# A change to a kernel

A Trainium2 kernel in Tile for eight cores. Each change is traced through the code before it is run; then its result is given, and at the end why.

## The inputs

From the reference program:

~~~python
kernel_name = 'mk_early_fusion_d1_tok_img1024_r4_6d58b0'
~~~

The reference program's inputs, by name, type and shape, before any split over the cores:

~~~text
x: bfloat16 [64, 3, 96, 96]
txt: bfloat16 [64, 32, 256]
L0_tok_W: bfloat16 [256, 768]
L0_tok_b: bfloat16 [256]
L0_tok_cls_token: bfloat16 [1, 1, 256]
L0_tok_pos_embedding: bfloat16 [1, 37, 256]
L0_attn_Wqkv: bfloat16 [256, 768]
L0_attn_bqkv: bfloat16 [768]
L0_attn_Wout: bfloat16 [256, 256]
L0_attn_bout: bfloat16 [256]
L0_ffn_wg: bfloat16 [256, 8]
L0_ffn_w1: bfloat16 [8, 256, 1024]
L0_ffn_b1: bfloat16 [8, 1024]
L0_ffn_w2: bfloat16 [8, 1024, 256]
L0_ffn_b2: bfloat16 [8, 256]
~~~

## The kernel

This version passes the check below. Parts that the changes do not touch are left out, as marked.

~~~python
from itertools import islice
import concourse.bass as bass
import concourse.tile as tile
from concourse import mybir
from concourse.libnrt import TRN2_NUM_CORES_PER_NODE, PhysicalAddress, get_dma_mask_from_physical, logical_to_physical_core_id
from concourse.masks import make_identity
from concourse.kernels.custom_comms.mesh import tile_mesh_allgather_device
F32 = mybir.dt.float32
BF = mybir.dt.bfloat16
U32 = mybir.dt.uint32
ALU = mybir.AluOpType
ACTF = mybir.ActivationFunctionType
AX = mybir.AxisListType
NT = 552
NTP = 640
E = 8
C = 192
CA = 128
CB = C - CA
CAP = 1104.0
GROUPS = [list(range(8))]
NP = [128, 128, 108, 108, 80]
OFF = [0, 128, 256, 364, 472]
def input_shard_spec():
    s = (("core_a", "core_b", "hbm"), None, None)
    return {"x": s + (None,), "txt": s}
def kernel(tc, ins, outs):
# ... lines 28 to 33 left out
    with tc.sbuf_pool(name="const", bufs=1) as cp, tc.sbuf_pool(name="sb", bufs=1) as sb, \
            tc.tile_pool(name="dr", bufs=1, space=bass.MemoryType.DRAM) as dr, \
# ... lines 36 to 38 left out
        ET = mybir.EngineType
        ms = tc.manual_schedule(engines={ET.PE, ET.Activation, ET.DVE, ET.Pool})
        ms.__enter__()
        xs = [ea.tile([96, 768], BF, name=f"xs{c}") for c in range(3)]
        for c, eng in enumerate((nc.sync, nc.scalar, nc.sync)):
            eng.dma_start(out=xs[c][:], in_=x[:, c].rearrange("b (r s) w -> b r (s w)", s=8))
        Wn = ea.tile([128, 2, 768], BF, name="Wn")
        for c, eng in enumerate((nc.scalar, nc.sync)):
            eng.dma_start(out=Wn[:, c], in_=ins["L0_tok_W"][c * 128:c * 128 + 128, :])
        wg = sb.tile([128, 2, 8], BF, name="wg")
        V = ea.tile([40, 256], BF, name="V")
        nc.scalar.dma_start(out=V[0:37], in_=ins["L0_tok_pos_embedding"][0])
        T = ea.tile([128, 2, 256], BF, name="T")
# ... lines 52 to 55 left out
        Wqkv = ea.tile([128, 2, 768], BF, name="Wqkv")
# ... lines 57 to 59 left out
        bkv = ea.tile([1, 512], BF, name="bkv")
        nc.sync.dma_start(out=bkv[:], in_=bqkv[:, 256:768])
        Vb = ea.tile([33, 256], BF, name="Vb")
        nc.sync.dma_start(out=Vb[32:33], in_=bqkv[:, 0:256])
        nc.sync.dma_start(out=Vb[0:32], in_=ins["L0_ffn_b1"].rearrange("e (j d) -> (e j) d", j=4))
        boutB = ea.tile([128, 256], BF, name="boutB")
        nc.sync.dma_start(out=boutB[:], in_=ins["L0_attn_bout"][:].partition_broadcast(128))
        Wout = ea.tile([128, 2, 256], BF, name="Wout")
        nc.sync.dma_start(out=Wout[:], in_=ins["L0_attn_Wout"].rearrange("(c p) e -> p c e", p=128))
        b2 = sb.tile([128, E, 256], BF, name="b2")
        b2s = sb.tile([128, E // 2, 256], BF, name="b2s")
        w1 = [sb.tile([128, 2, 1024], BF, name=f"w1_{e}") for e in range(E)]
        w2 = [sb.tile([128, 8, 256], BF, name=f"w2_{e}") for e in range(E)]
# ... lines 73 to 81 left out
        def iota(ap, pattern, base, mult=0):
            gp.iota(ap, pattern=pattern, base=base, channel_multiplier=mult, allow_small_or_imprecise_dtypes=True)
        ones = cp.tile([128, 512], BF, name="ones")
        nc.vector.memset(ones[:], 1.0)
        S = ea.tile([39, 3, 128], BF, name="S")
        nc.vector.memset(S[:], 0.0)
        eps = cp.tile([128, 1], F32, name="eps")
        nc.vector.memset(eps[:], 1e-5)
        avgb = cp.tile([128, 128], BF, name="avgb")
        nc.vector.memset(avgb[:], 1.0 / 256)
        onesf = cp.tile([1, 128], F32, name="onesf")
        nc.vector.memset(onesf[:], 1.0)
        ident = cp.tile([128, 128], BF, name="ident")
        make_identity(nc, ident[:])
        origc = cp.tile([128, 5], F32, name="origc")
        pv = cp.tile([128, 4], F32, name="pv")
# ... lines 98 to 113 left out
        iota69 = cp.tile([128, 8], F32, name="iota69")
        iota(iota69[:], [[69, 8]], 0)
        def pick(ap, pattern, base):
            gp.affine_select(out=ap, in_=ap, pattern=pattern, compare_op=ALU.not_equal, fill=1.0, base=base,
                             channel_multiplier=1)
# ... lines 119 to 124 left out
        sel = cp.tile([128, 5, 8], F32, name="sel")
        sel2 = cp.tile([128, 5, 8], F32, name="sel2")
        def image_select():
            nc.vector.tensor_tensor(out=sel[:], in0=origc[:].unsqueeze(2).to_broadcast([128, 5, 8]),
                                    in1=iota69[:].unsqueeze(1).to_broadcast([128, 5, 8]), op=ALU.subtract)
            nc.vector.tensor_scalar(out=sel2[:], in0=sel[:], scalar1=69.0, scalar2=None, op0=ALU.is_lt)
            nc.vector.scalar_tensor_tensor(out=sel[:], in0=sel[:], scalar=0.0, in1=sel2[:], op0=ALU.is_ge, op1=ALU.mult)
        origr = cp.tile([128, 5, 128], F32, name="origr")
        L = cp.tile([128, 5, NTP], BF, name="L")
        U = cp.tile([128, 128], BF, name="U")
        iotaC = cp.tile([128, C], BF, name="iotaC")
        iota8 = cp.tile([128, 8], F32, name="iota8")
        iotap = cp.tile([128, 2], F32, name="iotap")
        rmask = cp.tile([128, 8, 8], F32, name="rmask")
        def routing_consts():
            gp.affine_select(out=U[:], in_=ones[:, 0:128], pattern=[[1, 128]], compare_op=ALU.is_gt, fill=0.0,
                             base=0, channel_multiplier=-1)
            iota(iotaC[:], [[1, C]], 0)
            iota(iota8[:], [[1, 8]], 0)
            for p0, p1, col, base in ((0, 128, 0, 0), (0, 64, 1, CA), (64, 128, 1, CA)):
                iota(iotap[p0:p1, col:col + 1], [[0, 1]], base, 1)
            gp.memset(rmask[:], 1.0)
            gp.affine_select(out=rmask[:], in_=rmask[:], pattern=[[1, 8], [-1, 8]], compare_op=ALU.is_gt,
                             fill=0.0, base=0, channel_multiplier=0)
        def origins():
            gp.memset(origr[:], 2000.0)
            iota(origr[:, 0:2, :].rearrange("p t (b n) -> p (t b) n", b=4), [[69, 8], [1, 32]], 37)
            for j, nb in enumerate((3, 3, 2)):
                iota(origr[:, 2 + j, 0:36 * nb].rearrange("p (b n) -> p b n", b=nb), [[69, nb], [1, 36]], 1 + 207 * j)
            iota(origr[:, 4, 72:80], [[69, 8]], 0)
        def build_L(tiles):
            for i in tiles:
                gp.tensor_scalar(out=L[:, i], in0=origr[:].rearrange("p j q -> p (j q)"), scalar1=origc[:, i:i + 1],
                                 scalar2=None, op0=ALU.is_gt)
        xq = ea.tile([96, 3, 6, 8, 16], BF, name="xq")
        xT = ea.tile([128, 3, 2, 344], BF, name="xT")
        gp.memset(xT[:, :, :, 288:344], 0.0)
        Wt = ea.tile([128, 6, 256], BF, name="Wt")
        VT = sb.tile([128, 2, 33], F32, name="VT")
        wgf = ea.tile([128, 2, 9], F32, name="wgf")
        nc.vector.memset(wgf[:, :, 8:9], 1.0 / 256)
        whl = ea.tile([128, 2, 18], BF, name="whl")
        Vt = ea.tile([128, 2, 40], BF, name="Vt")
        TT = ea.tile([128, 2, 2, 128], BF, name="TT")
        WoT = ea.tile([128, 2, 256], BF, name="WoT")
        Wg = ea.tile([128, 2, 9], BF, name="Wg")
        graw = ea.tile([128, 8, 18], F32, name="graw")
        gsum = ea.tile([128, 8, 9], F32, name="gsum")
        Wwhl = ea.tile([128, 6, 18], BF, name="Wwhl")
        Vwhl = ea.tile([39, 18], BF, name="Vwhl")
        Hs = ea.tile([128, 5, 9], F32, name="Hs")
        xnT = ea.tile([128, 2, NTP], BF, name="xnT")
        hres = ea.tile([128, 5, 256], F32, name="hres")
        kvw = ea.tile([128, 5, 256], BF, name="kvw")
        kn = sb.tile([128, 5], F32, name="kn")
        selrk = sb.tile([128, 5, 8], BF, name="selrk")
        qb = ea.tile([128, 2, NTP], BF, name="qb")
        sqq = ea.tile([128, 2, NTP], BF, name="sqq")
        qk = ea.tile([128, 2, NTP], BF, name="qk")
        nc.vector.memset(qk[:, :, 256:NTP], 0.0)
        h2 = sb.tile([128, 5, 256], F32, name="h2")
        tm = sb.tile([128, 5, 256], BF, name="tm")
        wk_cm = tc.sbuf_pool(name="wk", bufs=5)
        wk = wk_cm.__enter__()
        def rsqrt(out_, in_, bias=None):
            nc.scalar.activation(out=out_, in_=in_, func=ACTF.Ln, **({} if bias is None else {"bias": bias}))
            nc.scalar.activation(out=out_, in_=out_, func=ACTF.Exp, scale=-0.5)
        with tc.psum_pool(name="ps", bufs=8) as pp:
            def ps(shape, dt, nm):
                return pp.tile(shape, dt, name=nm, tag="ps")
            def warm(k):
                w = ps([128, 512], F32, "warm")
                for _ in range(k):
                    nc.tensor.matmul(w[:], lhsT=ones[:, 0:128], rhs=ones[:], start=True, stop=True)
            def x_transpose(c, eng):
                xps = ps([128, 6, 96], BF, "xps")
                for w in range(6):
                    nc.tensor.transpose(xps[:, w, :], xq[:, c, w].rearrange("r s q -> r (s q)"), ident[0:96, 0:96])
                eng(out=xT[:, c, :, 0:288].rearrange("p s (r w) -> p s r w", w=6), in_=xps[:].rearrange("p w (r s) -> p s r w", s=2))
            def w_transpose(c, h, eng):
                wps = ps([128, 3, 128], BF, "wps")
                for q in range(3):
                    nc.tensor.transpose(wps[:, q, :], Wn[:, c, (3 * h + q) * 128:(3 * h + q) * 128 + 128], ident[:])
                eng(out=Wt[:, 3 * h:3 * h + 3, c * 128:c * 128 + 128], in_=wps[:])
            hsrc = {0: T[:, 0, :], 1: T[:, 1, :]}
            st, mv, xn, kvp, qps = {}, {}, {}, {}, {}
            rsd = sb.tile([128, 5], F32, name="rsd")
            mvs = sb.tile([128, 5, 2], F32, name="mvs")
            nshift = sb.tile([128, 5], F32, name="nshift")
            def patches(j):
                hps = ps([128, 256], F32, "hps")
                nc.tensor.matmul(hps[:], lhsT=S[:, j, :], rhs=V[0:39], start=True, stop=False, skip_group_check=True)
                for q in range(6):
                    nc.tensor.matmul(hps[:], lhsT=xT[:, q // 2, q % 2, 108 * j:108 * j + 128], rhs=Wt[:, q, :],
                                     start=False, stop=(q == 5), skip_group_check=True)
                hsrc[2 + j] = hps[:]
            def ln_stats(i):
                st = wk.tile([128, 6], F32, name="st")
                nc.vector.bn_stats(out=st[:], in_=hsrc[i])
                mv[i] = mvs[:, i]
                nc.vector.bn_aggr(out=mv[i], in_=st[:])
            def ln_rs(i):
                rsqrt(rsd[:, i:i + 1], mv[i][:, 1:2], eps[:])
            def ln_xn(i):
                xn[i] = wk.tile([128, 256], BF, name="xn")
                nc.vector.tensor_scalar(out=xn[i][:], in0=hsrc[i], scalar1=mv[i][:, 0:1], scalar2=rsd[:, i:i + 1],
                                        op0=ALU.subtract, op1=ALU.mult)
            def ln_transpose(i, eng):
                tps = ps([128, 2, 128], BF, "tps")
                for c in range(2):
                    nc.tensor.transpose(tps[:, c, :], xn[i][:, c * 128:c * 128 + 128], ident[:])
                eng(out=xnT[:, :, i * 128:i * 128 + 128], in_=tps[:])
            def residual(i):
                nc.vector.tensor_tensor(out=hres[:, i], in0=hsrc[i], in1=boutB[:], op=ALU.add)
            def kv_pe(i):
                kvp[i] = ps([128, 512], F32, "kvp")
                nc.tensor.matmul(kvp[i][:], lhsT=ones[0:1, 0:128], rhs=bkv[:], start=True, stop=False)
                for c in range(2):
                    nc.tensor.matmul(kvp[i][:], lhsT=xnT[:, c, i * 128:i * 128 + 128], rhs=Wqkv[:, c, 256:768],
                                     start=False, stop=(c == 1))
            def kv_post(i):
                ks = wk.tile([128, 256], BF, name="ks")
                scopy(out=ks[:], in_=kvp[i][:, 0:256])
                junk = wk.tile([128, 256], BF, name="junk")
                nc.scalar.activation(out=junk[:], in_=ks[:], func=ACTF.Square, accum_out=kn[:, i:i + 1])
                nc.vector.tensor_tensor(out=kvw[:, i], in0=ks[:], in1=kvp[i][:, 256:512], op=ALU.mult)
            def rk(i0, i1, root=True):
                if root:
                    rsqrt(kn[:, i0:i1], kn[:, i0:i1])
                nc.vector.tensor_tensor(out=selrk[:, i0:i1], in0=sel[:, i0:i1],
                                        in1=kn[:, i0:i1].unsqueeze(2).to_broadcast([128, i1 - i0, 8]), op=ALU.mult)
            def q_pe(t0, t1):
                for m in range(2):
                    qps[m] = ps([128, t1 - t0], F32, "qps")
                    for c in range(2):
                        nc.tensor.matmul(qps[m][:], lhsT=Wqkv[:, c, m * 128:m * 128 + 128], rhs=xnT[:, c, t0:t1],
                                         start=(c == 0), stop=(c == 1))
            def q_post(t0, t1):
                nc.vector.tensor_scalar(out=qb[:, 0, t0:t1], in0=qps[0][:], scalar1=VT[:, 0, 32:33], scalar2=None, op0=ALU.add)
                nc.scalar.activation(out=qb[:, 1, t0:t1], in_=qps[1][:], func=ACTF.Identity, bias=VT[:, 1, 32:33])
                for m in range(2):
                    if t0:
                        nc.scalar.activation(out=sqq[:, 1 - m, t0:t1], in_=qb[:, 1 - m, t0:t1], func=ACTF.Square)
                    else:
                        nc.vector.tensor_tensor(out=sqq[:, m, t0:t1], in0=qb[:, m, t0:t1], in1=qb[:, m, t0:t1], op=ALU.mult)
            def halves(eng, out_, in_):
                eng.tensor_copy(out=out_[:, ..., 0:9], in_=in_)
                eng.tensor_tensor(out=out_[:, ..., 9:18], in0=in_, in1=out_[:, ..., 0:9], op=ALU.subtract)
            def gate_centre():
                gps = ps([128, 8], F32, "gps")
                for c in range(2):
                    nc.tensor.matmul(gps[:], lhsT=avgb[:], rhs=wg[:, c], start=(c == 0), stop=(c == 1))
                nc.vector.tensor_tensor(out=wgf[:, :, 0:8], in0=wg[:], in1=gps[:].unsqueeze(1).to_broadcast([128, 2, 8]), op=ALU.subtract)
                halves(nc.vector, whl, wgf[:])
            def gate_transposes():
                vtp = ps([128, 2, 40], BF, "vtp")
                ttp = ps([128, 2, 2, 128], BF, "ttp")
                for c in range(2):
                    nc.tensor.transpose(vtp[:, c], V[:, c * 128:c * 128 + 128], ident[0:40, 0:40])
                for c in range(2):
                    for t in range(2):
                        nc.tensor.transpose(ttp[:, c, t], T[:, t, c * 128:c * 128 + 128], ident[:])
                yield
                scopy(out=Vt[:], in_=vtp[:])
                scopy(out=TT[:], in_=ttp[:])
                yield
            def gate_weights():
                gw = ps([128, 8, 18], F32, "gw")
                def g(out_, lhs, c, first=False):
                    nc.tensor.matmul(out_, lhsT=lhs, rhs=whl[:, c], start=first, stop=(c == 1), skip_group_check=True)
                for q in range(6):
                    for c in range(2):
# ... lines 297 to 299 left out
                for c in range(2):
                    g(gw[0:39, 7], Vt[:, c, 0:39], c)
                yield
                parts = ((slice(0, 128), slice(0, 7)), (slice(0, 39), slice(7, 8)))
                for p, k in parts:
                    vcopy(out=graw[p, k], in_=gw[p, k])
                yield
                for p, k in parts:
                    gp.tensor_tensor(out=gsum[p, k], in0=graw[p, k, 0:9], in1=graw[p, k, 9:18], op=ALU.add)
                halves(gp, Wwhl, gsum[:, 0:6])
                halves(gp, Vwhl, gsum[0:39, 7])
                yield
            def wout_transposes():
                wotp = ps([128, 2, 256], BF, "wotp")
                for c in range(2):
                    for m in range(2):
                        nc.tensor.transpose(wotp[:, c, m * 128:m * 128 + 128], Wout[:, m, c * 128:c * 128 + 128], ident[:])
                yield
                vcopy(out=WoT[:], in_=wotp[:])
                yield
            def wout_gate():
                w2p = ps([128, 2, 9], F32, "w2p")
                for m in range(2):
                    for c in range(2):
                        for h in range(2):
                            nc.tensor.matmul(w2p[:, m], lhsT=WoT[:, c, m * 128:m * 128 + 128], rhs=whl[:, c, 9 * h:9 * h + 9],
                                             start=(m == 0 and c == 0 and h == 0), stop=(c == 1 and h == 1), skip_group_check=True)
                vcopy(out=Wg[:], in_=w2p[:])
# ... lines 328 to 382 left out
            gws = gate_weights()
            next(gws)
            ln_xn(3)
            ln_stats(4)
            ln_rs(4)
            residual(2)
            kv_pe(1)
            ln_transpose(3, scopy)
            ln_xn(4)
            next(gws)
            next(gws)
            routing_consts()
            kv_post(0)
            residual(3)
            kv_pe(2)
            ln_transpose(4, scopy)
            wots = wout_transposes()
            next(wots)
            next(wots)
            residual(4)
            kv_post(1)
            vcopy(out=VT[:], in_=vps[:, :, 0:33])
            nc.vector.tensor_scalar(out=nshift[:], in0=mvs[:, :, 0], scalar1=-1.0, scalar2=None, op0=ALU.mult)
            rk(0, 2)
            q_pe(0, 256)
            kv_post(2)
            kv_pe(3)
            wout_gate()
            kv_pe(4)
            kv_post(3)
            q_post(0, 256)
            q_pe(256, 640)
            kv_post(4)
            rsqrt(kn[:, 2:5], kn[:, 2:5])
            Hps = gate_residual()
            q_post(256, 640)
            rk(2, 5, False)
            warm(1)
            kvT = ps([128, 2, 8], F32, "kvT")
            for c in range(2):
                for i in range(5):
                    nc.tensor.matmul(kvT[:, c, :], lhsT=kvw[0:NP[i], i, c * 128:c * 128 + 128], rhs=selrk[0:NP[i], i],
                                     start=(i == 0 and c == 0), stop=(i == 4), skip_group_check=True)
            kvs = sb.tile([128, 2, 8], BF, name="kvs")
            vcopy(out=kvs[:], in_=kvT[:])
            def times_kv(eng, c, t0, b0, nb, n):
                f = lambda a: a[:, c, t0:t0 + nb * n].rearrange("p (b n) -> p b n", b=nb)
                eng.tensor_tensor(out=f(qk), in0=f(qb), in1=kvs[:, c, b0:b0 + nb].unsqueeze(2).to_broadcast([128, nb, n]), op=ALU.mult)
            for t0, b0, nb, n in ((0, 0, 8, 32), (256, 0, 3, 36), (384, 3, 3, 36), (512, 6, 2, 36), (584, 0, 8, 1)):
                for c in range(2):
                    times_kv(gp if t0 and c else nc.vector, c, t0, b0, nb, n)
            nc.vector.tensor_tensor(out=Hs[:], in0=Hps[:, :, 0:9], in1=gsum[:, 6:7].to_broadcast([128, 5, 9]), op=ALU.add)
            warm(2)
            qnp = ps([128, 5], F32, "qnp")
            for j in range(5):
                for c in range(2):
                    nc.tensor.matmul(qnp[:, j:j + 1], lhsT=sqq[:, c, j * 128:j * 128 + 128], rhs=ones[:, 0:1],
                                     start=(j == 0 and c == 0), stop=(c == 1), skip_group_check=True)
            rq = sb.tile([128, 5], F32, name="rq")
            rsqrt(rq[:], qnp[:])
            ops_ = {}
            lgp = ps([128, 5, 9], F32, "lgp")
            for i in range(5):
                ops_[i] = ps([128, 256], F32, "ops_")
                for c in range(2):
                    nc.tensor.matmul(ops_[i][:], lhsT=qk[:, c, i * 128:i * 128 + 128], rhs=Wout[:, c, :], start=(c == 0), stop=(c == 1))
                for c in range(2):
                    nc.tensor.matmul(lgp[:, i], lhsT=qk[:, c, i * 128:i * 128 + 128], rhs=Wg[:, c], start=(i == 0 and c == 0),
                                     stop=(c == 1), skip_group_check=True)
            warm(8)
            var = sb.tile([128, 5], F32, name="var")
            rs2 = sb.tile([128, 5], F32, name="rs2")
            def second(i):
                nc.vector.scalar_tensor_tensor(out=h2[:, i], in0=ops_[i][:], scalar=rq[:, i:i + 1], in1=hres[:, i], op0=ALU.mult, op1=ALU.add)
                junk = wk.tile([128, 256], BF, name="junk")
                nc.scalar.activation(out=junk[:], in_=h2[:, i], func=ACTF.Square, bias=nshift[:, i:i + 1], accum_out=var[:, i:i + 1])
            lg9 = sb.tile([128, 5, 9], F32, name="lg9")
            second(0)
            nc.vector.tensor_tensor(out=Hs[:], in0=Hps[:, :, 9:18], in1=Hs[:], op=ALU.add)
            second(1)
            second(2)
            nc.vector.tensor_tensor(out=lg9[:], in0=lgp[:], in1=rq[:].unsqueeze(2).to_broadcast([128, 5, 9]), op=ALU.mult)
            second(3)
            nc.vector.tensor_tensor(out=lg9[:], in0=lg9[:], in1=Hs[:], op=ALU.add)
            second(4)
            mx = sb.tile([128, 5, 8], F32, name="mx")
            ix = sb.tile([128, 5, 8], U32, name="ix")
            for i in range(5):
                nc.vector.max(out=mx[:, i, :], in_=lg9[:, i, 0:8])
            dm = sb.tile([128, 5], F32, name="dm")
            nc.vector.tensor_tensor(out=dm[:], in0=lg9[:, :, 8], in1=nshift[:], op=ALU.add)
            for i in range(5):
                nc.vector.max_index(out=ix[:, i, :], in_max=mx[:, i, :], in_values=lg9[:, i, 0:8])
            nc.vector.tensor_tensor(out=dm[:], in0=dm[:], in1=dm[:], op=ALU.mult)
            nmean = sb.tile([128, 5], F32, name="nmean")
            nc.vector.tensor_scalar(out=nmean[:], in0=lg9[:, :, 8], scalar1=-1.0, scalar2=None, op0=ALU.mult)
            M = sb.tile([128, 5, 2, 8], BF, name="M")
            nc.vector.tensor_tensor(out=M[:], in0=iota8[:].unsqueeze(1).unsqueeze(1).to_broadcast([128, 5, 2, 8]),
                                    in1=ix[:, :, 0:2].unsqueeze(3).to_broadcast([128, 5, 2, 8]), op=ALU.is_equal)
            nc.vector.scalar_tensor_tensor(out=var[:], in0=var[:], scalar=1.0 / 256, in1=dm[:], op0=ALU.mult, op1=ALU.subtract)
            rsqrt(rs2[:], var[:], eps[:])
            Ms = sb.tile([128, 5, 8], BF, name="Ms")
            nc.vector.tensor_tensor(out=Ms[:], in0=M[:, :, 0], in1=M[:, :, 1], op=ALU.add)
            rps = ps([128, 5, 8], F32, "rps")
            for i in range(5):
                nc.tensor.matmul(rps[:, i, :], lhsT=U[:], rhs=Ms[:, i], start=(i == 0), stop=(i == 0), skip_group_check=True)
            for i in range(4):
                for j in range(i + 1, 5):
                    nc.tensor.matmul(rps[:, j, :], lhsT=ones[0:NP[i], 0:128], rhs=Ms[0:NP[i], i], start=False, stop=(i == j - 1), skip_group_check=True)
            Mf = M[:].rearrange("p i k e -> p i (k e)")
            cps = ps([128, 16], F32, "cps")
            for i in range(5):
                nc.tensor.matmul(cps[:], lhsT=ones[0:NP[i], 0:128], rhs=Mf[0:NP[i], i], start=(i == 0), stop=(i == 4))
            warm(4)
            big = sb.tile([128, 5, 8], F32, name="big")
            nc.vector.tensor_scalar(out=big[:], in0=Ms[:], scalar1=-1000.0, scalar2=1000.0, op0=ALU.mult, op1=ALU.add)
            nm = sb.tile([128, 5], F32, name="nm")
            nc.vector.tensor_tensor(out=nm[:], in0=nmean[:], in1=rs2[:], op=ALU.mult)
            def normed(eng, i):
                eng.tensor_scalar(out=tm[:, i], in0=h2[:, i], scalar1=nmean[:, i:i + 1], scalar2=rs2[:, i:i + 1], op0=ALU.add, op1=ALU.mult)
            build_L((4,))
            normed(gp, 2)
            normed(gp, 1)
            normed(nc.vector, 0)
            for i in range(3, 5):
                nc.scalar.activation(out=tm[:, i], in_=h2[:, i], func=ACTF.Identity, scale=rs2[:, i:i + 1], bias=nm[:, i:i + 1])
            dl = sb.tile([128, 5, 8], F32, name="dl")
            nc.vector.tensor_tensor(out=dl[:], in0=mx[:], in1=mx[:, :, 0:1].to_broadcast([128, 5, 8]), op=ALU.subtract)
            sp = sb.tile([128, 5, 8], F32, name="sp")
            nc.vector.tensor_tensor(out=sp[:], in0=rps[:], in1=big[:], op=ALU.add)
            nc.vector.tensor_tensor(out=dl[:], in0=dl[:], in1=rs2[:].unsqueeze(2).to_broadcast([128, 5, 8]), op=ALU.mult)
            mine = sb.tile([1, 16], F32, name="mine")
            nc.scalar.copy(out=mine[:], in_=cps[0:1])
            every = sb.tile([1, 8, 16], F32, name="every")
            tile_mesh_allgather_device(tc, every[:], mine[:], "R p f -> S p R f", replica_groups=GROUPS)
            sp_b = sb.tile([128, 5, 8], BF, name="sp_b")
            nc.scalar.copy(out=sp_b[:], in_=sp[:])
            ex = sb.tile([128, 5, 8], F32, name="ex")
            nc.scalar.activation(out=ex[:], in_=dl[:], func=ACTF.Exp)
            first_gelu = sb.tile([1, 1], F32, name="first_gelu")
            nc.scalar.activation(out=first_gelu[:], in_=ex[0:1, 0, 0:1], func=ACTF.Gelu)
            Pe = {}
            def build_P(e):
                Pe[e] = pPool.tile([128, 5, C], BF, name="P")
                for i in range(5):
                    nc.vector.tensor_scalar(out=Pe[e][:, i, :], in0=iotaC[:], scalar1=sp[:, i, e:e + 1], scalar2=None, op0=ALU.is_equal)
            build_P(0)
        wk_cm.__exit__(None, None, None)
        ea_cm.__exit__(None, None, None)
        with tc.psum_pool(name="ps2", bufs=1) as pp, tc.psum_pool(name="ps3", bufs=2) as pq, \
                tc.sbuf_pool(name="ff", bufs=2) as ff, tc.sbuf_pool(name="hP", bufs=4) as hP, \
                tc.sbuf_pool(name="tP", bufs=1) as tP, \
                tc.sbuf_pool(name="fin", bufs=1) as fin:
            def misc(shape):
                return pp.tile(shape, F32, name="misc", tag="misc")
            accs = [pp.tile([128, 2, 256], F32, name=f"acc{b}") for b in range(3)]
            def acc(j, n=128):
                return accs[j % 3][0:n, j // 3, :]
            rows = [128, 128, 128, 128, 40]
            spans = [((0, 4), (37, 69), 0, 0), ((4, 8), (37, 69), 1, 0), ((0, 3), (1, 37), 2, 0), ((3, 6), (1, 37), 3, 0),
                     ((6, 8), (1, 37), 4, 0), ((0, 8), (0, 1), 4, 72)]
            hg = fin.tile([128, 5, 256], F32, name="hg")
            def residual_in_order():
                hd = dr.tile([NT, 256], F32, name="hd")
                hv = hd[:].rearrange("(b t) d -> b t d", b=8)
                for (b0, b1), (t0, t1), i, p in spans:
                    nc.sync.dma_start(out=hv[b0:b1, t0:t1], in_=h2[p:p + (b1 - b0) * (t1 - t0), i])
                nc.sync.dma_start(out=hg[:, 0:4], in_=hd[0:512].rearrange("(i p) d -> p i d", p=128))
                nc.sync.dma_start(out=hg[0:40, 4], in_=hd[512:NT])
            def in_order(out_, lo, hi):
                ov = out_[:, 0:NT].rearrange("p (b t) -> p b t", b=8)
                for eng, o, i, b in ((vcopy, ov[:, :, 37:69], lo[:, 0:256], 8), (vcopy, ov[:, 0:3, 1:37], lo[:, 256:364], 3),
                                     (scopy, ov[:, 3:8, 1:37], hi[:, 0:180], 5), (scopy, ov[:, :, 0:1], hi[:, 180:188], 8)):
                    eng(out=o, in_=i.rearrange("p (b t) -> p b t", b=b))
            rank = sb.tile([128, 5, 2, 8], F32, name="rank")
            build_P(1)
            xg, hTs, yA, yC, PA, PC = {}, {}, {}, {}, {}, {}
            def mm(*a, **k):
                return lambda: nc.tensor.matmul(*a, **k)
            def gather(e):
                xps = pp.tile([128, 2, C], F32, name="xps")
                xg[e] = ff.tile([128, 2, C], BF, name="xg")
                for c in range(2):
                    for i in range(5):
                        yield mm(xps[:, c, :], lhsT=tm[0:NP[i], i, c * 128:c * 128 + 128], rhs=Pe[e][0:NP[i], i, :],
                                 start=(i == 0), stop=(i == 4))
                yield lambda: nc.vector.tensor_copy(out=xg[e][:], in_=xps[:])
            def layer1(e, hc):
                if hc == 0:
                    hTs[e] = hP.tile([128, 8, C], BF, name="hT")
                hps = pq.tile([128, C], F32, name="hps")
                for c in range(2):
                    nc.tensor.matmul(hps[:], lhsT=w1[e][:, c, hc * 128:hc * 128 + 128], rhs=xg[e][:, c, :],
                                     start=(c == 0), stop=(c == 1))
                r = e * 4 + hc // 2
                nc.scalar.activation(out=hTs[e][:, hc, :], in_=hps[:], func=ACTF.Gelu, bias=VT[:, hc % 2, r:r + 1])
            def layer2_own(e):
                yps = pp.tile([128, 256], F32, name="yps", tag="yps")
                for hc in range(8):
                    yield mm(yps[:], lhsT=hTs[e][:, hc, 0:CA], rhs=w2[e][:, hc, :], start=(hc == 0), stop=(hc == 7))
                yA[e] = sb.tile([128, 256], BF, name=f"yA{e}")
                yield lambda: nc.vector.tensor_tensor(out=yA[e][:], in0=yps[:], in1=b2[:, e], op=ALU.add)
            def layer2_shared(p):
                yps = misc([128, 2, 128])
                def f():
                    for d in range(2):
                        for c in range(2):
                            for hc in range(8):
                                nc.tensor.matmul(yps[:, c, 64 * d:64 * d + 64], lhsT=w2[2 * p + d][:, hc, c * 128:c * 128 + 128],
                                                 rhs=hTs[2 * p + d][:, hc, CA:C], start=(d == 0 and c == 0 and hc == 0),
                                                 stop=(hc == 7), skip_group_check=True)
                yield f
                yT = ff.tile([128, 2, 128], BF, name="yT")
                yield lambda: scopy(out=yT[:], in_=yps[:])
                tps = pp.tile([128, 256], BF, name="misc", tag="misc")
                def turn():
                    for c in range(2):
                        nc.tensor.transpose(tps[:, c * 128:c * 128 + 128], yT[:, c], ident[:])
                yield turn
                yC[p] = sb.tile([128, 256], BF, name=f"yC{p}")
                yield lambda: nc.vector.tensor_tensor(out=yC[p][:], in0=tps[:], in1=b2s[:, p], op=ALU.add)
            def select(PT, p0, p1, col, e):
                nc.vector.scalar_tensor_tensor(out=PT[p0:p1, 0:NT], in0=spB[p0:p1, e, 0:NT], scalar=iotap[p0:p1, col:col + 1],
                                               in1=gB[p0:p1, e, 0:NT], op0=ALU.is_equal, op1=ALU.mult)
            def combine(PT, y, tiles=range(5), first=False):
                for i in tiles:
                    yield mm(acc(i), lhsT=PT[:, 128 * i:128 * i + 128], rhs=y[:], start=first and i < 2, stop=False, skip_group_check=True)
            PTs = {k: tP.tile([128, NTP], BF, name=f"PT{i}") for i, k in enumerate([*range(8), *(("s", p) for p in range(4))])}
            for t in PTs.values():
                nc.gpsimd.memset(t[:, NT:NTP], 0.0)
            def select_own(e):
                yield lambda: select(PTs[e], 0, 128, 0, e)
            def pool_select_own(e):
                gp.tensor_scalar(out=PTs[e][:, 0:NT], in0=spB[:, e, 0:NT], scalar1=iotap[:, 0:1], scalar2=None, op0=ALU.is_equal)
                gp.tensor_tensor(out=PTs[e][:, 0:NT], in0=PTs[e][:, 0:NT], in1=gB[:, e, 0:NT], op=ALU.mult)
            def select_shared(p):
                yield lambda: select(PTs["s", p], 0, 64, 1, 2 * p)
                yield lambda: select(PTs["s", p], 64, 128, 1, 2 * p + 1)
            def combine_own(e):
                yield from combine(PTs[e], yA[e])
            def combine_shared(p):
                yield from combine(PTs["s", p], yC[p])
            def run(*gens):
                for g in gens:
                    for f in g:
                        f()
            def row_bcast(src, nm, res):
                sbf = src
                rowT = sb.tile([8, NTP], BF, name=nm + "T")
                nc.gpsimd.memset(rowT[:, NT:NTP], 0.0)
                tps = [misc([8, 364]), pp.tile([8, 188], F32, name="yps", tag="yps")]
                def f():
                    for i in range(5):
                        h, a = i // 3, OFF[i] - OFF[i // 3 * 3]
                        nc.tensor.matmul(tps[h][:, a:a + NP[i]], lhsT=sbf[0:NP[i], i], rhs=ident[0:NP[i], 0:NP[i]],
                                         start=(i % 3 == 0), stop=True, skip_group_check=True)
                    in_order(rowT, tps[0], tps[1])
                yield f
                dd = dr.tile([8, NT], BF, name=nm + "D")
                nc.sync.dma_start(out=dd[:], in_=rowT[:, 0:NT])
                bb = sb.tile([128, E, NT], BF, name=nm + "B")
                for e0, e1 in ((0, 2), (2, 8)):
                    nc.sync.dma_start(out=bb[:, e0:e1].rearrange("p e t -> p (e t)"),
                                      in_=dd[e0:e1].rearrange("e t -> (e t)").partition_broadcast(128))
                res.append((rowT, bb))
            spr, gr = [], []
            run(gather(0))
            rows_sp = row_bcast(sp_b, "sp", spr)
            next(rows_sp)()
            kps = accs[2][:, 1, 0:80].rearrange("p (j f) -> p j f", j=5)
            def residuals():
                for j in range(5):
                    for i in range(5):
                        yield mm(kps[:, j, :], lhsT=L[0:NP[i], i, j * 128:j * 128 + 128], rhs=Mf[0:NP[i], i],
                                 start=(i == 0 and j == 0), stop=(i == 4), skip_group_check=True)
            def step(e, n, *gens):
                rest = (f for g in gens for f in g)
                for hc in range(8):
                    layer1(e, hc)
                    for _ in range(n * hc // 8, n * (hc + 1) // 8):
                        f = next(rest, None)
                        if f is not None:
                            f()
                for f in rest:
                    f()
            def result(j, out_):
                nc.vector.tensor_tensor(out=out_, in0=acc(j, rows[j]), in1=hg[0:rows[j], j], op=ALU.add)
            def extra_unit(e, base):
                so, P, Pg, xo, hT, y, PT = extra
                nc.vector.tensor_scalar(out=so[:, 0:5], in0=sp[:, :, e], scalar1=float(base), scalar2=None, op0=ALU.subtract)
                vcopy(out=so[:, 5:10], in_=g[:, :, e])
                for i in range(5):
                    nc.vector.tensor_scalar(out=P[:, i, 0:128], in0=iotaC[:, 0:128], scalar1=so[:, i:i + 1], scalar2=None, op0=ALU.is_equal)
                    nc.vector.tensor_scalar(out=Pg[:, i, 0:128], in0=iotaC[:, 0:128], scalar1=so[:, i:i + 1],
                                            scalar2=so[:, 5 + i:6 + i], op0=ALU.is_equal, op1=ALU.mult)
                xps = pp.tile([128, 2, C], F32, name="xps")
                for c in range(2):
                    for i in range(5):
                        nc.tensor.matmul(xps[:, c, 0:128], lhsT=tm[0:NP[i], i, c * 128:c * 128 + 128],
                                         rhs=P[0:NP[i], i, 0:128], start=(i == 0), stop=(i == 4))
                nc.vector.tensor_copy(out=xo[:, :, 0:128], in_=xps[:, :, 0:128])
                for hc in range(8):
                    hps = pq.tile([128, C], F32, name="hps")
                    for c in range(2):
                        nc.tensor.matmul(hps[:, 0:128], lhsT=w1[e][:, c, hc * 128:hc * 128 + 128], rhs=xo[:, c, 0:128],
                                         start=(c == 0), stop=(c == 1))
                    r = e * 4 + hc // 2
                    nc.scalar.activation(out=hT[:, hc, 0:128], in_=hps[:, 0:128], func=ACTF.Gelu, bias=VT[:, hc % 2, r:r + 1])
                yps = pp.tile([128, 256], F32, name="yps", tag="yps")
                for hc in range(8):
                    nc.tensor.matmul(yps[:], lhsT=hT[:, hc, 0:128], rhs=w2[e][:, hc, :], start=(hc == 0), stop=(hc == 7))
                nc.vector.tensor_tensor(out=y[:], in0=yps[:], in1=b2[:, e], op=ALU.add)
                pps = [misc([128, 364]), pp.tile([128, 188], F32, name="yps", tag="yps")]
                for i in range(5):
                    a = OFF[i] - OFF[i // 3 * 3]
                    nc.tensor.matmul(pps[i // 3][:, a:a + NP[i]], lhsT=Pg[0:NP[i], i, 0:128], rhs=ident[0:NP[i], 0:NP[i]],
                                     start=(i % 3 == 0), stop=True, skip_group_check=True)
                in_order(PT, pps[0], pps[1])
                run(combine(PT, y))
            def delayed(fn):
                yield fn
            ev = sb.tile([128, 8, 16], F32, name="ev")
            def capacity():
                evp = misc([128, 128])
                nc.tensor.matmul(evp[:], lhsT=onesf[:], rhs=every[:].rearrange("p r f -> p (r f)"), start=True, stop=True)
                scopy(out=ev[:].rearrange("p r f -> p (r f)"), in_=evp[:])
                evm = sb.tile([128, 8, 24], F32, name="evm")
                gp.tensor_tensor(out=evm[:, :, 0:16], in0=ev[:], in1=mymask[:].unsqueeze(2).to_broadcast([128, 8, 16]), op=ALU.mult)
                gp.tensor_copy(out=evm[:, :, 16:24], in_=ev[:, :, 0:8])
                for h in (4, 2, 1):
                    gp.tensor_tensor(out=evm[:, 0:h], in0=evm[:, 0:h], in1=evm[:, h:2 * h], op=ALU.add)
                gp.tensor_tensor(out=evm[:, 0, 8:16], in0=evm[:, 0, 8:16], in1=evm[:, 0, 16:24], op=ALU.add)
                gk = sb.tile([128, 5, 2, 8], F32, name="gk")
                gp.tensor_tensor(out=gk[:], in0=rank[:], op=ALU.add,
                                 in1=evm[:, 0, 0:16].rearrange("p (k e) -> p k e", k=2).unsqueeze(1).to_broadcast([128, 5, 2, 8]))
                gp.tensor_scalar(out=gk[:], in0=gk[:], scalar1=CAP, scalar2=None, op0=ALU.is_lt)
                gp.tensor_tensor(out=gk[:], in0=gk[:], in1=Mg[:], op=ALU.mult)
                g = sb.tile([128, 5, 8], BF, name="g")
                gp.tensor_tensor(out=g[:], in0=gk[:, :, 0], in1=gk[:, :, 1], op=ALU.add)
                return g
            def largest_count():
                cnt = sb.tile([1, 8, 8], F32, name="cnt")
                nc.vector.tensor_tensor(out=cnt[:], in0=ev[0:1, :, 0:8], in1=ev[0:1, :, 8:16], op=ALU.add)
                nc.vector.tensor_reduce(out=cnt[:, 0, 0:1], in_=cnt[:].rearrange("p r e -> p (r e)"), axis=AX.X, op=ALU.max)
                nc.vector.tensor_copy(out=cnti[:], in_=cnt[:, 0, 0:1])
            def cap_gen():
                gl.append(capacity())
                yield lambda: None
            allo = [fin.tile([rows[j], 8, 256], BF, name=f"allo{j}") for j in range(5)]
            cnti = sb.tile([1, 1], mybir.dt.int32, name="cnti")
            gl = []
            step(0, 37, gather(1), delayed(lambda: build_P(2)), rows_sp, residuals())
            spB = spr[0][1]
            mymask = cp.tile([128, 8], F32, name="mymask")
            nc.vector.tensor_copy(out=mymask[:], in_=rmask[:].rearrange("p q r -> p (q r)")[:, bass.ds(pid * 8, 8)])
            vcopy(out=rank[:].rearrange("p i k e -> p i (k e)"), in_=kps)
            build_P(3)
            z = sb.tile([128, 5], F32, name="z")
            nc.vector.tensor_reduce(out=z[:], in_=ex[:], axis=AX.X, op=ALU.add)
            s2 = sb.tile([128, 5], F32, name="s2")
            nc.vector.tensor_reduce(out=s2[:], in_=ex[:, :, 0:2], axis=AX.X, op=ALU.add)
            nc.vector.scalar_tensor_tensor(out=s2[:], in0=z[:], scalar=1e-9, in1=s2[:], op0=ALU.mult, op1=ALU.max)
            nc.vector.reciprocal(out=s2[:], in_=s2[:])
            gv = sb.tile([128, 5, 2], F32, name="gv")
            nc.vector.tensor_tensor(out=gv[:], in0=ex[:, :, 0:2], in1=s2[:].unsqueeze(2).to_broadcast([128, 5, 2]), op=ALU.mult)
            Mg = sb.tile([128, 5, 2, 8], F32, name="Mg")
            gp.tensor_tensor(out=Mg[:], in0=M[:], in1=gv[:].unsqueeze(3).to_broadcast([128, 5, 2, 8]), op=ALU.mult)
            step(1, 20, gather(2), layer2_own(0))
            build_P(4)
            ga = gather(3)
            sh = layer2_shared(0)
            step(2, 25, islice(ga, 3), cap_gen(), ga, islice(sh, 2), layer2_own(1), sh)
            g = gl[0]
            for j in range(5):
                gp.memset(allo[j][:, 1:8], 0.0)
            ga = gather(4)
            build_P(5)
            step(3, 21, islice(ga, 6), row_bcast(g, "g", gr), ga, layer2_own(2))
            gB = gr[0][1]
            for e in (3, 5, 6, 7):
                pool_select_own(e)
            residual_in_order()
            largest_count()
            build_P(6)
            sh1 = layer2_shared(1)
            step(4, 28, gather(5), islice(sh1, 2), select_own(0), layer2_own(3), sh1, select_own(1), select_shared(0))
            build_P(7)
            most = nc.values_load(cnti[0:1, 0:1], min_val=0, max_val=2 * NT)
            def part(p, tiles):
                yield from combine(PTs[p], yC[p[1]] if isinstance(p, tuple) else yA[p], tiles, p == 0)
            first, others = (0,), (1, 2, 3, 4)
            step(5, 25, gather(6), part(0, first), select_own(2), layer2_own(4), part(1, first), select_shared(1))
            step(6, 26, gather(7), part(("s", 0), first), select_own(4), layer2_own(5),
                 part(2, first), select_shared(2), part(3, first))
            sh2 = layer2_shared(2)
            step(7, 18, part(("s", 1), first), islice(sh2, 2), select_shared(3), layer2_own(6), sh2,
                 part(4, first), part(5, first))
            sh3 = layer2_shared(3)
            run(islice(sh3, 2), part(("s", 2), first), layer2_own(7), part(6, first), sh3)
            late = (0, 1, ("s", 0), 2, 3, ("s", 1), 4, 5, ("s", 2), 6)
            for j in range(5):
                for p in (late if j else ()) + (7, ("s", 3)):
                    run(part(p, (j,)))
                result(j, allo[j][:, 0])
            ms.__exit__(None, None, None)
            with tc.collective(replica_groups=GROUPS, shared_outs=[a[:, 1:8] for a in allo], sems=5) as cc:
                for arm in tc.SwitchCoreId([mybir.EngineType.Pool], n=TRN2_NUM_CORES_PER_NODE):
                    r = arm.logical % 8
                    dst = logical_to_physical_core_id(arm.logical - r)
                    if r:
                        pa = PhysicalAddress.from_phys(dst)
                        for j in range(5):
                            cc.remote_dma(allo[j][:, r], allo[j][:, 0], remote_sem=cc.sems[j], pid=pa.pnc, routing_id=pa.rid,
                                          dma_engine_mask=get_dma_mask_from_physical(arm.pa.phys, dst))
                    else:
                        cc.wait_entry_barrier(synchronizes=[a[:, 1:8] for a in allo])
                        inc = sum(bin(get_dma_mask_from_physical(logical_to_physical_core_id(arm.logical + s), dst)).count("1")
                                  for s in range(1, 8))
                        for j in range(5):
                            cc.wait_inc(cc.sems[j], inc, acquire=[allo[j][:, 1:8]])
            of = out.rearrange("(r b) t d -> (b t) r d", r=8)
            def store(j):
                nc.sync.dma_start(out=of[128 * j:128 * j + rows[j]], in_=allo[j][:])
            with tc.If(rank_id < 1, preferred_fallthrough_block=True):
                for j in range(5):
                    store(j)
            extra = [fin.tile([128] + sh, dt, name=f"extra{i}") for i, (sh, dt) in enumerate(
                (([10], F32), ([5, 128], BF), ([5, 128], BF), ([2, 128], BF), ([8, 128], BF), ([256], BF), ([NTP], BF)))]
            nc.gpsimd.memset(extra[-1][:, NT:NTP], 0.0)
            with tc.If(most > C, preferred_fallthrough_block=False):
                for e in range(E):
                    extra_unit(e, C)
                with tc.If(most > C + 128):
                    for e in range(E):
                        extra_unit(e, C + 128)
                        extra_unit(e, C + 256)
                for j in range(5):
                    again = fin.tile([rows[j], 256], BF, name=f"again{j}")
                    result(j, again[:])
                    tile_mesh_allgather_device(tc, allo[j][:], again[:], "R p f -> S p R f", replica_groups=GROUPS, stream="again")
                    store(j)
~~~

## The check

Each version is built for the chip and then run in the instruction-level simulator with its race detector on. The run must end, and the outputs must be finite and agree with the reference within bounds. A version can fail by a data race, a semaphore race, a deadlock, NaN or inf, wrong values, a read of memory that it has not written, or a refusal by the build. The simulator fills memory that was never written with NaN and refuses most reads of bytes that still belong to an earlier tile. Tile gives a tile its slot at its first write; tiles of one tag take their slots in the order in which the code first writes them, while other ready work may be reordered; a deadlock over slots is found when the kernel is built.

## Change 1, to the kernel above

~~~diff
--- before.py
+++ after.py
@@ -584,14 +584,15 @@
                 yield lambda: nc.vector.tensor_tensor(out=yA[e][:], in0=yps[:], in1=b2[:, e], op=ALU.add)
             def layer2_shared(p):
                 yps = misc([128, 2, 128])
-                def f():
-                    for d in range(2):
+                def f(ds):
+                    for d in ds:
                         for c in range(2):
                             for hc in range(8):
                                 nc.tensor.matmul(yps[:, c, 64 * d:64 * d + 64], lhsT=w2[2 * p + d][:, hc, c * 128:c * 128 + 128],
                                                  rhs=hTs[2 * p + d][:, hc, CA:C], start=(d == 0 and c == 0 and hc == 0),
                                                  stop=(hc == 7), skip_group_check=True)
-                yield f
+                yield lambda: f((0,))
+                yield lambda: f((1,))
                 yT = ff.tile([128, 2, 128], BF, name="yT")
                 yield lambda: scopy(out=yT[:], in_=yps[:])
                 tps = pp.tile([128, 256], BF, name="misc", tag="misc")
@@ -751,7 +752,7 @@
             build_P(4)
             ga = gather(3)
             sh = layer2_shared(0)
-            step(2, 25, islice(ga, 3), cap_gen(), ga, islice(sh, 2), layer2_own(1), sh)
+            step(2, 26, islice(ga, 3), cap_gen(), ga, islice(sh, 3), layer2_own(1), sh)
             g = gl[0]
             for j in range(5):
                 gp.memset(allo[j][:, 1:8], 0.0)
@@ -765,24 +766,28 @@
             largest_count()
             build_P(6)
             sh1 = layer2_shared(1)
-            step(4, 28, gather(5), islice(sh1, 2), select_own(0), layer2_own(3), sh1, select_own(1), select_shared(0))
+            step(4, 29, gather(5), islice(sh1, 3), select_own(0), layer2_own(3), sh1, select_own(1), select_shared(0))
             build_P(7)
             most = nc.values_load(cnti[0:1, 0:1], min_val=0, max_val=2 * NT)
             def part(p, tiles):
                 yield from combine(PTs[p], yC[p[1]] if isinstance(p, tuple) else yA[p], tiles, p == 0)
             first, others = (0,), (1, 2, 3, 4)
             step(5, 25, gather(6), part(0, first), select_own(2), layer2_own(4), part(1, first), select_shared(1))
-            step(6, 26, gather(7), part(("s", 0), first), select_own(4), layer2_own(5),
-                 part(2, first), select_shared(2), part(3, first))
+            step(6, 26, gather(7), part(("s", 0), first), select_own(4), part(2, first), select_shared(2), part(3, first), layer2_own(5))
             sh2 = layer2_shared(2)
-            step(7, 18, part(("s", 1), first), islice(sh2, 2), select_shared(3), layer2_own(6), sh2,
+            step(7, 19, part(("s", 1), first), islice(sh2, 3), select_shared(3), layer2_own(6), sh2,
                  part(4, first), part(5, first))
             sh3 = layer2_shared(3)
-            run(islice(sh3, 2), part(("s", 2), first), layer2_own(7), part(6, first), sh3)
             late = (0, 1, ("s", 0), 2, 3, ("s", 1), 4, 5, ("s", 2), 6)
+            def late_parts(j):
+                for p in late + (7, ("s", 3)):
+                    yield from part(p, (j,))
+            parts = [late_parts(j) for j in range(5)]
+            run(islice(sh3, 1), layer2_own(7), islice(sh3, 2), part(("s", 2), first), part(6, first), islice(parts[1], 2),
+                part(7, first), islice(sh3, 1), islice(parts[1], 1), sh3, islice(parts[1], 4), part(("s", 3), first))
             for j in range(5):
-                for p in (late if j else ()) + (7, ("s", 3)):
-                    run(part(p, (j,)))
+                if j:
+                    run(parts[j])
                 result(j, allo[j][:, 0])
             ms.__exit__(None, None, None)
             with tc.collective(replica_groups=GROUPS, shared_outs=[a[:, 1:8] for a in allo], sems=5) as cc:
~~~

### Trace

1. Hunks in the diff's order.
 - Hunk 1, `layer2_shared`: the body `f()` becomes `f(ds)`, yielded twice as `f((0,))` and `f((1,))`. It touches the `misc` tile `yps` (one PSUM bank, one slot), and reads `w2` and `hTs`.
 - Hunk 2, step 2: budget 25 to 26, and `islice(sh, 2)` to `islice(sh, 3)`.
 - Hunk 3a, step 4: 28 to 29, with `islice(sh1, 3)`.
 - Hunk 3b, step 6: `layer2_own(5)` moves behind `part(2, first)`, `select_shared(2)` and `part(3, first)`.
 - Hunk 3c, step 7: 18 to 19, with `islice(sh2, 3)`.
 - Hunk 3d, tail: `late_parts(j)` generators are added; the final `run` interleaves `sh3`, `layer2_own(7)`, first-tile parts and some of `parts[1]`. The closing loop drains `parts[j]` only for j of 1 or more. Banks `accs[0..2]` are touched.

2. Hunk 1, accumulation bits. `yps` is [128, 2, 128] fp32, 1 KiB, in one bank. `start=(d == 0 and c == 0 and hc == 0)` is true only on the first matmul of `f((0,))`. In `f((1,))`, d=1 addresses columns 64 to 127 of each c, with start false throughout. Would those add onto stale data? The Trainium skill's PSUM page says the first flagged matmul clears the bits of the whole bank on the quadrants written, and an unflagged matmul overwrites where the bit is clear. All outputs span 128 partitions, so hc=0 of each new column block overwrites and hc=1..7 add. The order of the 32 matmuls is unchanged: d=0 c=0, d=0 c=1, d=1 c=0, d=1 c=1.

3. Could something clear that bank between the two halves? In steps 2, 4 and 7 the two halves sit in one `islice(..., 3)`, with only `layer1` matmuls possibly between them; those write `hps` in pool `pq`, another bank. In the tail, `layer2_own(7)` lies between, writing the tile of tag "yps", a different slot from tag "misc". Two live tiles never share a bank, so the bits of the first half survive.

4. Closures: `yield lambda: f((0,))` captures the local `f`, `yps` and `p`, which are fixed per generator. The loop variable d comes from `for d in ds`. No name is rebound late.

5. Budgets. The generator now yields five items: f0, f1, scopy, turn, add.
 - Step 2: 3 + 1 + 8 from `ga` (11 items), then 3 + 9 + 2 = 26.
 - Step 4: 11 + 3 + 1 + 9 + 2 + 1 + 2 = 29.
 - Step 6: 11 + 1 + 1 + 1 + 2 + 1 + 9 = 26.
 - Step 7: 1 + 3 + 2 + 9 + 2 + 1 + 1 = 19.
 Each matches its constant, and `for f in rest: f()` would drain any remainder anyway.

6. Slot order for tag "misc" in step 2. `capacity()` takes `evp` when `cap_gen` is advanced, after three `ga` items; `sh` starts only later, so its `yps` comes after `evp` has been read by `scopy(out=ev...)`. Then `tps` (also "misc") is first written in `turn`, after the third item has emitted the `scopy` that reads `yps`. With `islice(sh, 3)` that scopy is still before `layer2_own(1)`, as it was. In step 4 the only other user in flight is `sh1` itself. The single slot passes on in code order.

7. Step 6 reorder. `part(2, first)` reads `PTs[2]`, written by `select_own(2)` in step 5, and `yA[2]`, from step 3. `part(3, first)` reads `PTs[3]`, from `pool_select_own(3)` after step 3, and `yA[3]`, from step 4. `layer2_own(5)` reads `hTs[5]`, finished in step 5. The next reader of `yA[5]` is `part(5, first)` in step 7, so moving the producer to the end of step 6 is early enough. On the DVE, `select_shared(2)` now precedes the yA[5] add; it needs only `spB`, `gB` and `iotap`. No wait points forward in program order.

8. `hT` slots (four buffers). hT[6] reuses the slot of hT[2], last read in step 4; hT[7] that of hT[3], also last read in step 4 by `sh1`. Step 6 delaying its reads of hT[5] hurts nothing, since no hT[9] exists.

9. Tail, traced item by item:
 - `islice(sh3, 1)`: f0, reads hTs[6].
 - `layer2_own(7)`: eight matmuls on hTs[7], then the add into yA[7].
 - `islice(sh3, 2)`: f1 on hTs[7], then scopy to yT.
 - `part(("s", 2), first)`: yC[2] from step 7. `part(6, first)`: yA[6] from step 7.
 - `islice(parts[1], 2)`: p=0 and p=1 for tile 1.
 - `part(7, first)`: yA[7], just written.
 - `islice(sh3, 1)`: turn. `islice(parts[1], 1)`: ("s", 0).
 - `sh3`: the yC[3] add.
 - `islice(parts[1], 4)`: 2, 3, ("s", 1), 4.
 - `part(("s", 3), first)`: yC[3].
 Does `yC[3]` raise a KeyError when `part(("s", 3), first)` is built as an argument? No: `part` is a generator function, and `yC[p[1]]` is evaluated at its first advance, after `sh3` is exhausted. An `islice` stops without pulling an extra item, so `sh3` yields 1 + 2 + 1 + 1 = 5.

10. Completeness of the sums. Tile 0 receives 0 and 1 (step 5), ("s",0), 2 and 3 (step 6), ("s",1), 4 and 5 (step 7), then ("s",2), 6, 7 and ("s",3): twelve units, once each. `parts[0]` is never advanced, so nothing is counted twice. Tile 1 receives 2 + 1 + 4 = 7 early, and 5, ("s",2), 6, 7, ("s",3) in the loop: twelve. Tiles 2 to 4 get twelve in the loop.

11. Start flags on the accumulators. `acc(1)` is `accs[1][:, 0]` and `acc(4)` is `accs[1][:, 1]`. `start=first and i < 2` fires for tile 1 on its first unit, p=0, now inside the tail `run`. Nothing has written acc(4) before it, so clearing the bank loses nothing; acc(4) later overwrites once, then adds. `acc(3)` shares the bank of acc(0), cleared by p=0 in step 5. `acc(2)` shares its bank with `kps`, whose start cleared the bits while only columns 0 to 79 of the second half were set; acc(2) columns stay clear. PSUM matmuls land in issue order by the skill's PSUM page, so the flagged one precedes the others.

12. Bank conflict: is `result(0, ...)`, a DVE read of `accs[0]`, now concurrent with a PE write there? The matmuls emitted right behind it are `parts[1]` into `accs[1]`, then `parts[2]` into `accs[2]`. `parts[3]` returns to `accs[0]` afterwards, a same-bank dependency Tile serializes. `result(1)` against `parts[4]` on `accs[1]` has the same protection.

13. Names: `parts` inside `gate_weights` is that function's own local, so the kernel-level list does not disturb it. `late` is assigned before `late_parts` runs. Nothing new is allocated; matmul operands keep bf16 from SBUF into fp32 PSUM. The left-out lines (`scopy`, `vcopy`, pools) are not altered.

14. Weighing: the diff permutes the same instructions, and each producer is emitted before its consumer. The riskiest new access is `part(("s", 3), first)` reading yC[3] after the interleaved `sh3`; it closes at the bare `sh3` argument, which emits the yC[3] add first. The early start on `accs[1]` closes at `start=first and i < 2`. The forecast is a pass.

Verdict before the run: it passes the check (chance of passing: 93 in 100).

### Result

The version passed the check.

## Why change 1 passed

A near version read memory that it had not written, or went out of bounds:

~~~text
concourse.bass_interp.WorkerFailure: Worker process crashed during simulation: 1 (exit code 1), 2 (exit code 1), 3 (exit code 1), 4 (exit code 1), 5 (exit code 1), 6 (exit code 1), 7 (exit code 1), 8 (exit code 1)
Worker 1 raised RuntimeError: Attempt to read data for psum tensor acc1_826 (id: 51) accessed memory that's potentially conflicting with
- warm_762 (line 194, id: 49)
(The other workers' errors are in this exception's `raised`, and on stderr.)
~~~

From that version to this one:

~~~diff
--- before.py
+++ after.py
@@ -780,5 +780,8 @@
             sh3 = layer2_shared(3)
             late = (0, 1, ("s", 0), 2, 3, ("s", 1), 4, 5, ("s", 2), 6)
-            parts = [(f for p in late + (7, ("s", 3)) for f in part(p, (j,))) for j in range(5)]
+            def late_parts(j):
+                for p in late + (7, ("s", 3)):
+                    yield from part(p, (j,))
+            parts = [late_parts(j) for j in range(5)]
             run(islice(sh3, 1), layer2_own(7), islice(sh3, 2), part(("s", 2), first), part(6, first), islice(parts[1], 2),
                 part(7, first), islice(sh3, 1), islice(parts[1], 1), sh3, islice(parts[1], 4), part(("s", 3), first))
~~~

The easiest place to break is the binding of the tile number in the deferred generators. The near version built `parts = [(f for p in late + (7, ("s", 3)) for f in part(p, (j,))) for j in range(5)]`. By Python's rules only the first iterable of a generator expression is evaluated at once; `j` is looked up when the generator is advanced. By then the list is complete and `j` is 4, so all five generators would emit matmuls for tile 4.

`acc(j)` is `accs[j % 3][0:n, j // 3, :]`, so tile 4 lands in `accs[1][:, 1]` and tile 1, `accs[1][:, 0]`, is never written. The start flag is lost with it: `start=first and i < 2` is false for tile 4 even at p = 0, so no matmul clears the written-bits of that bank. The `warm` matmuls cover all 512 columns and leave those bits set, so the first matmul for tile 4 adds onto the old bytes, which is a read of them. `result(0, ...)` is safe, because tile 0 gets its parts through `first`; `result(1, ...)` would then read the half that was never written. The message fits: a read of psum tensor `acc1_826` met bytes still belonging to `warm_762`, a [128, 512] fp32 tile that fills a bank. The message names the two tensors but not the instruction; in the order of the code the adding matmul comes before `result(1, ...)`.

In the passing version `def late_parts(j)` makes `j` a parameter, fixed by the call `late_parts(j)`, so `parts[1]` writes tile 1, including its `start=first and i < 2` matmul at p = 0. With that, each tile gets its twelve units once.

The trace in hindsight. The forecast was right. Steps 9 to 11 decided it: twelve units per tile and the `accs[1]` start. They took `parts[1]` to mean tile 1 without showing how `j` is fixed. Step 4 tested late binding only in `layer2_shared`; the risk the near run exposes lay in `late_parts(j)`, and step 13 looked only at the list's name and at when `late` is assigned.

Step 8 is false where hT[3] is "also last read in step 4 by `sh1`": `islice(sh1, 3)` issues both matmul halves first, and `layer2_own(3)` reads hTs[3] afterwards, still in step 4, so the conclusion stands. The budgets 26, 29, 26 and 19 recount correctly. The build settles the tag "misc" slot order; the simulator pass settles the split accumulation there, not on the chip.

To carry over. When matmuls are deferred into a list of generators, check how each one gets its tile index: a generator expression reads the loop variable when advanced, while a generator function fixes it as an argument, and a wrong index can leave a PSUM accumulator unwritten and its bank without a start flag.
